# Window attention, ten surface-flow steps, then a residual convolution chain

A Trainium2 kernel in raw Bass, and a series of changes to it. Each change is traced through the code, then its result is given.

`build` runs `attention_stage`, `surface_stage` and `conv_chain` in turn, with the DRAM tensors `attended` and `flowed` between them. In `surface_stage` each of `TOTAL` units passes through software-pipelined slots: the tensor queue forms stencils in four PSUM tensors, the scalar queue copies, squares and takes `Ln` and `Exp`, and the vector queue clips and multiplies. The gpsimd queue adds tensors with accumulating DMAs: `q2` into `p2`, `Ha` and `m` into `Hc`, `B2` into `nK`, and `ds` into `u`. Most working buffers have two parities, and the hand-overs are semaphore counts, mostly one per unit from an engine and 16 per DMA. `conv_chain` loads groups into a ring of four slots on the sync queue, mixes and adds on vector, convolves on tensor, and stores `outs` from the scalar queue.

## The inputs

The reference program's inputs, by name, type and shape:

~~~text
x: float32 [4, 16, 512, 512]
L0_conv_pos_w: float32 [16, 1, 3, 3]
L0_conv_pos_b: float32 [16]
L0_conv_alpha1: float32 [1, 1, 16]
L0_conv_beta1: float32 [1, 1, 16]
L0_conv_color1: float32 [16, 16]
L0_conv_qkv_w: float32 [48, 16]
L0_conv_qkv_b: float32 [48]
L0_conv_proj_w: float32 [16, 16]
L0_conv_proj_b: float32 [16]
L0_conv_alpha2: float32 [1, 1, 16]
L0_conv_beta2: float32 [1, 1, 16]
L0_conv_color2: float32 [16, 16]
L0_conv_fc1_w: float32 [64, 16]
L0_conv_fc1_b: float32 [64]
L0_conv_fc2_w: float32 [16, 64]
L0_conv_fc2_b: float32 [16]
L1_conv_alpha_param: float32 []
L1_conv_beta_param: float32 []
L2_conv_w1: float32 [16, 16, 3, 3]
L2_conv_b1: float32 [16]
L2_conv_w2: float32 [16, 16, 3, 3]
L2_conv_b2: float32 [16]
L3_conv_w1: float32 [16, 16, 3, 3]
L3_conv_b1: float32 [16]
L3_conv_w2: float32 [16, 16, 3, 3]
L3_conv_b2: float32 [16]
~~~

## The kernel

This version passes the check below. Parts that the changes do not touch are left out, as marked.

~~~python
from contextlib import ExitStack
import concourse.bass as bass
from concourse import mybir
F32 = mybir.dt.float32
F32R = mybir.dt.float32r
ALU = mybir.AluOpType
ACT = mybir.ActivationFunctionType
AX = mybir.AxisListType
STEPS = 10
def attention_stage(nc, x, dst, wt, DST_PAD=2):
    P = 128
    B, C, HP, WP = x.shape
    H, W = HP - 2, WP - 2
    WS = 8
    N = WS * WS
    HEADS, HD = 2, C // 2
    WR = P // C
    WC = 8
    CW = WC * WS
    T = WC * N
    RG = WR // 2
    SROWS = WR * WS
    STRIPS, PAIRS = H // SROWS, W // (2 * CW)
    BODIES = B * STRIPS * PAIRS
    CHUNKS = 2 * BODIES
    with ExitStack() as ctx:
        def sb(n, shape):
            return ctx.enter_context(nc.sbuf_tensor("att_" + n, shape, F32))
        def sem(n):
            return ctx.enter_context(nc.semaphore("att_" + n))
        def psum(n, shape):
            return ctx.enter_context(nc.psum_tensor("att_" + n, shape, F32))
# ... lines 33 to 80 left out
        TURNS = [(1, 0), (0, 0), (0, 1), (1, 1), (3, 1), (2, 1), (3, 0), (2, 0)]
        def turned(i, rg, half):
            return i * 8 + TURNS.index((rg, half))
        STEPS_OF_CONV = 10
        TAPS = [(1, 1)] + [(dy, dx) for dy in range(3) for dx in range(3) if (dy, dx) != (1, 1)]
        def wait(eng, s, value):
            if not isinstance(value, int) or value > 0:
                eng.wait_ge(s, value)
# ... lines 89 to 97 left out
        def there(c):
            return not isinstance(c, int) or 0 <= c < CHUNKS
        def after(eng, *users):
            for s, c in users:
                if there(c):
                    eng.wait_ge(s, c + 1)
                    return
        block = ctx.enter_context(nc.Block())
        @block.sync
        def _(sp):
            for t, name in ((color, "color"), (qkv_raw, "qkv"), (fc1_raw, "fc1"), (w_proj, "proj"), (w_fc2, "fc2"),
                            (ident, "ident"), (vec, "vec"), (pick, "pick")):
                sp.dma_start(t[:], wt[name]).then_inc(w_in, 16)
            def place(k, n):
                return k // (STRIPS * n), (k // n) % STRIPS, k % n
            def load(i, par):
                b, s, c = place(i, 2 * PAIRS)
                wait(sp, conv_step, (i - 1) * STEPS_OF_CONV)
                for w in range(WR):
                    src = x[bass.ds(b, 1), :, bass.ds(s * SROWS + w * WS, WS + 2), bass.ds(c * CW, CW + 2)]
                    sp.dma_start(xin[w * C:(w + 1) * C, par, :, :], src.rearrange("a c r w -> (a c) r w")).then_inc(x_in[par], 16)
            def store(k, half):
                b, s, c = place(k, PAIRS)
                sp.wait_ge(row_copied, (k + 1) * 2)
                for w in range(WR):
                    to = dst[bass.ds(b, 1), :, bass.ds(s * SROWS + w * WS + DST_PAD, WS), bass.ds(c * (2 * CW), 2 * CW)]
                    sp.dma_start(to.rearrange("a c r w -> (a c) r w"),
                                 out_rows[w * C:(w + 1) * C, half, :, :]).then_inc(out_stored[half], 16)
            for i in range(7):
                load(i, i % 2)
            with sp.Fori(0, (BODIES - 4) // 2) as k:
                for half in range(2):
                    load(k * 4 + half * 2 + 7, 1)
                    store(k * 2 + half, half)
                    load(k * 4 + half * 2 + 8, 0)
            load(CHUNKS - 1, 1)
            for k in range(BODIES - 4, BODIES):
                store(k, k % 2)
            for half in range(2):
                sp.wait_ge(out_stored[half], 16 * WR * (BODIES // 2))
        @block.tensor
        def _(pe):
# ... lines 140 to 213 left out
            def query(i, par):
                if not there(i):
                    return
                pe.wait_ge(conv_step, (i + 1) * STEPS_OF_CONV)
                after(pe, (x2_done, i - 2), (q_split, i - 1))
                pe.matmul(ps_m[1], w_qkv[:, 0, :], xs[:, par, :], start=True, stop=True).then_inc(q_made, 1)
            def key(i, par):
                if not there(i):
                    return
                after(pe, (y_done, i - 3), (rec_made, i - 2), (k_split, i - 1))
                pe.matmul(ps_m[0], w_qkv[:, 1, :], xs[:, par, :], start=True, stop=True).then_inc(k_made, 1)
            def value(i, par):
                if not there(i):
# ... lines 227 to 244 left out
            def project(i):
                if not there(i):
                    return
                pe.wait_ge(o_done, i + 1)
                after(pe, (gelu_done[1], i - 1), (v_split, i))
                pe.matmul(ps_m[1], w_proj[:, :], o_sb[:, :], start=True, stop=True).then_inc(proj_made, 1)
            def slot(i, turn4):
                par = turn4 % 2
                o = 1 - par
                value(i - 1, o)
                turn(i - 1, 2, 1)
                scores(i, par, 0)
                fc1(i - 2, par, 0)
                values(i - 1, o, 0)
                turn(i - 1, 3, 0)
                fc1(i - 2, par, 1)
                turn(i - 1, 2, 0)
                scores(i, par, 1)
                sums(i - 1, o)
                turn(i, 1, 0)
                values(i - 1, o, 1)
                turn(i, 0, 0)
                project(i - 1)
                turn(i, 0, 1)
                fc2(i - 2, par)
                turn(i, 1, 1)
                query(i + 1, o)
                turn(i, 3, 1)
                key(i + 1, o)
            every_slot(pe, slot, 5)
        @block.scalar
        def _(act):
# ... lines 277 to 287 left out
            def exps(i, rg):
                if not there(i):
                    return
                act.wait_ge(sub_done[rg], i + 1)
                act.activation(pr[:, rg].rearrange("p a m -> p (a m)"), pr[:, rg].rearrange("p a m -> p (a m)"),
                               ACT.Exp).then_inc(exp_done[rg], 1)
# ... lines 294 to 322 left out
            def reciprocals(i):
# ... lines 324 to 326 left out
                wait(act, o_done, i)
                act.activation(rec[:, :], ps_m[0], ACT.Ln).then_inc(ln_done, 1)
                act.wait_ge(ln_done, i + 1)
                act.activation(rec[:, :], rec[:, :], ACT.Exp, scale=-1.0).then_inc(rec_made, 1)
            def gelu(i, par, p):
                if not there(i):
                    return
                act.wait_ge(f1_made[p], i + 1)
                wait(act, f2_made, i - 1)
                act.activation(hid[:, par, 2 * p:2 * p + 2].rearrange("p j t -> p (j t)"), ps_mm[:, :, :].rearrange("p j t -> p (j t)"),
                               ACT.Gelu, bias=b_fc1[:, 0:1]).then_inc(gelu_done[p], 1)
            def to_rows(i, turn4):
                if not there(i):
# ... lines 340 to 346 left out
            def slot(i, turn4):
                par = turn4 % 2
                o = 1 - par
                exps(i - 1, 2)
                move_t(i - 1, o, 0, 1)
                move_t(i - 1, o, 1, 1)
                split_q(i, par)
                move_t(i - 1, o, 3, 1)
                split_k(i, par)
                move_t(i - 1, o, 2, 1)
                split_v(i - 1, o)
                gelu(i - 2, par, 0)
                to_rows(i - 3, (turn4 - 3) % 4)
                move_t(i - 1, o, 3, 0)
                gelu(i - 2, par, 1)
                act.preload_act_table_set("natural_log_exp_and_others")
                move_t(i - 1, o, 2, 0)
                exps(i, 1)
                exps(i, 0)
                move_t(i, par, 1, 0)
                reciprocals(i - 1)
                exps(i, 3)
                move_t(i, par, 0, 0)
            every_slot(act, slot)
        @block.vector
        def _(dve):
# ... lines 373 to 379 left out
            dve.tensor_tensor(b_fc1[:, :], ps_mm[:, 0, 3:4], b_fc1_in, ALU.add)
            dve.tensor_tensor(b_qkv[:, :], ps_mm[:, 0, 0:3], b_qkv_in, ALU.add).then_inc(setup, 1)
            dve.wait_ge(setup, 3)
            dve.tensor_scalar(q_bias[:, :], q_scale, b_qkv[:, 0:1], None, ALU.mult)
            dve.tensor_scalar(k_bias[:, :], head_mask, b_qkv[:, 1:2], None, ALU.mult).then_inc(w_ready, 1)
            dve.wait_ge(w_made, 2)
            dve.tensor_tensor(b_out[:, :], ps_mm[:, 0, 4:5], b_proj, ALU.add).then_inc(w_ready, 1)
            dve.wait_ge(w_ready, 2)
            def conv(i, par, steps):
                if not there(i):
                    return
                for st in steps:
                    dy, dx = TAPS[st] if st < len(TAPS) else (1, 1)
                    view = xin[:, par, dy:dy + WS, dx:dx + CW]
                    if st == 0:
                        wait(dve, conv_step, i * STEPS_OF_CONV)
                        dve.wait_ge(x_in[par], (i + (2 - par)) * (8 * WR))
                        dve.tensor_scalar(acc[:, :, :], view, pos_w[:, 4:5], pos_b, ALU.mult, ALU.add).then_inc(conv_step, 1)
                        continue
                    dve.wait_ge(conv_step, i * STEPS_OF_CONV + st)
                    if st < len(TAPS):
                        w = pos_w[:, 3 * dy + dx:3 * dy + dx + 1]
                        dve.scalar_tensor_tensor(out=acc[:, :, :], in0=view, scalar=w, in1=acc[:, :, :],
                                                 op0=ALU.mult, op1=ALU.add).then_inc(conv_step, 1)
                    else:
                        wait(dve, x2_done, i - 1)
                        windows = [a.rearrange("p y (w x) -> p w y x", x=WS) for a in (acc[:, :, :], view)]
                        dve.tensor_tensor(xs[:, par, :].rearrange("p (w y x) -> p w y x", y=WS, x=WS), *windows,
                                          ALU.add).then_inc(conv_step, 1)
            def top(i, rg):
                if not there(i):
# ... lines 411 to 427 left out
            def residual(i, par):
                if not there(i):
                    return
                dve.wait_ge(proj_made, i + 1)
                wait(dve, y_done, i - 1)
                dve.scalar_tensor_tensor(out=x2[:, par, :], in0=ps_m[1], scalar=b_out[:, 0:1], in1=xs[:, par, :],
                                         op0=ALU.add, op1=ALU.add).then_inc(x2_done, 1)
            def finish(i, par):
                if not there(i):
                    return
                dve.wait_ge(f2_made, i + 1)
                wait(dve, row_copied, i)
                dve.scalar_tensor_tensor(out=y_sb[:, :], in0=ps_m[0], scalar=b_fc2, in1=x2[:, par, :],
                                         op0=ALU.add, op1=ALU.add).then_inc(y_done, 1)
            def slot(i, turn4):
                par = turn4 % 2
                o = 1 - par
                conv(i + 1, o, range(5, 7))
                top(i, 1)
                top(i, 0)
                top(i, 3)
                top(i, 2)
                divide(i - 1)
                conv(i + 1, o, range(7, 8))
                residual(i - 1, o)
                conv(i + 1, o, range(8, 10))
                finish(i - 2, par)
                conv(i + 2, par, range(0, 5))
            every_slot(dve, slot)
def attention_weights(a):
    import numpy as np
    C, WR, HID = 16, 8, 64
    f = np.float32
    def blocks(m):
        i, o = m.shape
        z = np.zeros((WR, i, WR, o), m.dtype)
        for r in range(WR):
            z[r, :, r, :] = m
        return z.reshape(WR * i, WR * o)
    def tile(v):
        return np.tile(np.asarray(v).reshape(-1), 128 // np.asarray(v).size).reshape(128, 1)
# ... lines 469 to 473 left out
    vec = np.concatenate(
        [np.tile(a["pos_w"].reshape(C, 9), (WR, 1)), tile(a["pos_b"]), tile(a["alpha1"]), tile(a["beta1"]), tile(a["alpha2"]),
# ... lines 476 to 490 left out
def surface_consts():
    import numpy as np
    R = 64
# ... lines 494 to 510 left out
    return np.tile(np.stack(mats, axis=1).astype(np.float32), (2, 1, 1))
def surface_stage(nc, x1, u10, mats, alpha_in, beta_in, STEPS):
    P = 128
    IMAGES, HP, W = x1.shape
    HALO = 2
    H = HP - 2 * HALO
    R = 64
    OWN = R - 2 * HALO
    KT = 4
    REST = H - 2 * KT * OWN - 2 * HALO
    BLOCK = REST + 2 * HALO
    GI = 8
    HI = GI // 2
    GROUPS = IMAGES // GI
    UNITS = HI * KT + 1
    FIRST = HI // 2
    REST_UNIT = FIRST * KT
    TOTAL = GROUPS * STEPS * UNITS
    NM = mats.shape[1]
    EPS = 1e-6
    DT = 0.01
    TAPS = {
# ... lines 533 to 538 left out
    ORDER = "BpAqC"
    TOP = [OWN * b for b in range(KT)]
    REST_TOP = TOP[-1] + OWN
    TOP += [REST_TOP + REST + OWN * b for b in range(KT)]
    OWNED = [(0 if b == 0 else HALO, R if b == 2 * KT - 1 else R - HALO) for b in range(2 * KT)]
    LOW, HIGH = slice(0, R), slice(R, P)
    TILES = [(0, LOW, LOW), (0, HIGH, HIGH), (1, LOW, HIGH), (1, HIGH, LOW)]
    HALVES = [(0, slice(0, P), slice(0, P)), (1, LOW, HIGH), (1, HIGH, LOW)]
    def unit0(j):
        return j * KT + (1 if j >= FIRST else 0)
    with ExitStack() as ctx:
        def sb(name, shape, dt=F32):
            return ctx.enter_context(nc.sbuf_tensor(name, shape, dt))
        def sem(name):
            return ctx.enter_context(nc.semaphore(name))
# ... lines 554 to 567 left out
        banks = [ctx.enter_context(nc.psum_tensor(f"surf_ps{i}", [P, 2, W], F32)) for i in range(4)]
# ... lines 569 to 580 left out
        k_made, k_clipped, h_scaled, h_clipped, s_done, s_clipped = (
            sem(n) for n in ("k_made", "k_clipped", "h_scaled", "h_clipped", "s_done", "s_clipped"))
        def here(unit):
            return not isinstance(unit, int) or 0 <= unit < TOTAL
        def wait(eng, s, value):
            if not isinstance(value, int) or value > 0:
                eng.wait_ge(s, value)
        def flat(ap):
            return ap.rearrange("p t w -> p (t w)")
        def buf(n, par):
            return flat(bufs[n][:, par])
        def both(pair, par):
            return pair[:, par].rearrange("p n t w -> p (n t w)")
        def bank(name):
            return banks["pABqC".index(name) % 4]
        block = ctx.enter_context(nc.Block())
        @block.sync
        def _(sp):
# ... lines 599 to 602 left out
            def landed(c):
                sp.wait_ge(moved, c)
                sp.sem_inc(batches, 1)
            def load_pair(g, j):
                for t in range(2):
                    img = g * GI + (j + t * HI)
                    for b in range(2 * KT):
                        sp.dma_start(u[R * (b % 2):R * (b % 2) + R, unit0(j) + b // 2, t, 2:W + 2],
                                     x1[bass.ds(img, 1), HALO + TOP[b]:HALO + TOP[b] + R, :].rearrange("a p w -> p (a w)")).then_inc(moved, 16)
            def load_rests(g):
                for t in range(2):
                    for j in range(HI):
                        img = g * GI + (j + t * HI)
                        sp.dma_start(u[j * BLOCK:(j + 1) * BLOCK, REST_UNIT, t, 2:W + 2],
                                     x1[bass.ds(img, 1), HALO + REST_TOP:HALO + REST_TOP + BLOCK, :].rearrange("a p w -> p (a w)")).then_inc(moved, 16)
            def store_pair(g, j):
                for t in range(2):
                    img = g * GI + (j + t * HI)
                    for b in range(2 * KT):
                        lo, hi = OWNED[b]
                        sp.dma_start(u10[bass.ds(img, 1), HALO + TOP[b] + lo:HALO + TOP[b] + hi, :].rearrange("a p w -> p (a w)"),
                                     u[R * (b % 2) + lo:R * (b % 2) + hi, unit0(j) + b // 2, t, 2:W + 2]).then_inc(moved, 16)
            def store_rests(g):
                for t in range(2):
                    for j in range(HI):
                        img = g * GI + (j + t * HI)
                        sp.dma_start(u10[bass.ds(img, 1), 2 * HALO + REST_TOP:2 * HALO + REST_TOP + REST, :].rearrange("a p w -> p (a w)"),
                                     u[j * BLOCK + HALO:(j + 1) * BLOCK - HALO, REST_UNIT, t, 2:W + 2]).then_inc(moved, 16)
            def edge_rows(j):
                a, b = unit0(j), unit0(j) + KT - 1
                sp.dma_start(u[0:1, a], u[1:2, a]).then_inc(moved, 16)
                sp.dma_start(u[P - 1:P, b], u[P - 2:P - 1, b]).then_inc(moved, 16)
                return 2
# ... lines 636 to 663 left out
            EX = 16 * (6 * HI + 4 * HI)
            STEP_A = REST_UNIT + 1
            def exchange(done, before):
# ... lines 667 to 681 left out
                sp.sem_inc(unit_ready, UNITS - STEP_A + 1)
            def boundary(g, done, before, load):
                c = before
                for j in range(HI):
# ... lines 686 to 706 left out
            BD = 16 * (2 * (loads_pair * HI + rests) + 2 * HI)
            GROUP_MOVES = (STEPS - 1) * EX + BD
# ... lines 709 to 718 left out
        def _(pe):
            pe.wait_ge(init_loaded, 48)
            def unit(n, k, first):
                pe.wait_ge(unit_ready, n + 1)
                for name in ORDER:
                    taps, ps = TAPS[name], bank(name)
                    if name == "C":
                        pe.wait_ge(copied["p"], n + 1)
                    elif not first:
                        pe.wait_ge(copied["C" if name == "p" else name], n)
                    pe.sem_inc(taps_begun, 1)
                    for i, (off, mat) in enumerate(taps):
                        for t, rows, out in TILES:
                            mm = pe.matmul(ps[out, t, :], matf[rows, mat, :], u[rows, k, t, off + 2:off + 2 + W],
                                           start=(i == 0), stop=(i == len(taps) - 1))
                    mm.then_inc(made[name], 1)
            for k in range(UNITS):
                unit(k, k, k == 0)
            for k in range(UNITS, 5 * UNITS):
                unit(k, k % UNITS, False)
            with pe.Fori(5 * UNITS, TOTAL, 5 * UNITS) as n:
                for k in range(5 * UNITS):
                    unit(n + k, k % UNITS, False)
        @block.scalar
        def _(act):
            act.preload_act_table_set("natural_log_exp_and_others")
            def slot(n, par):
                o = 1 - par
                if here(n):
                    act.wait_ge(made["p"], n + 1)
                    wait(act, pq_done, n - 1)
                    act.activation(buf("pc", par), flat(bank("p")[:, :, :]), ACT.Copy).then_inc(copied["p"], 1)
                    act.wait_ge(made["A"], n + 1)
                    wait(act, t1_done, n - 1)
                    wait(act, ac_done, n - 1)
                    act.activation(buf("Ac", par), flat(bank("A")[:, :, :]), ACT.Copy).then_inc(copied["A"], 1)
                    act.wait_ge(made["q"], n + 1)
                    act.activation(buf("qc", par), flat(bank("q")[:, :, :]), ACT.Copy).then_inc(copied["q"], 1)
                if here(n - 3):
                    act.wait_ge(pow_ln, n - 2)
                    act.activation(buf("rH", o), buf("rH", o), ACT.Exp, scale=-1.0).then_inc(rh_done, 1)
                if here(n):
                    act.wait_ge(made["B"], n + 1)
                    wait(act, m_done, n - 1)
                    wait(act, squared["B"], n - 1)
                    act.activation(buf("Bc", par), flat(bank("B")[:, :, :]), ACT.Copy).then_inc(copied["B"], 1)
                if here(n - 2):
                    act.wait_ge(g_sum, (n - 1) * 16)
                    wait(act, k_made, n - 3)
                    act.activation(buf("rK", par), buf("p2", par), ACT.Square, bias=1.0).then_inc(den_squared, 1)
                    act.wait_ge(den_squared, n - 1)
                    act.activation(buf("rK", par), buf("rK", par), ACT.Ln, bias=EPS).then_inc(den_ln, 1)
                    wait(act, s_done, n - 3)
                    act.activation(buf("rH", par), buf("p2", par), ACT.Ln, bias=1.0 + EPS).then_inc(g_ln, 1)
                if here(n):
                    act.wait_ge(made["C"], n + 1)
                    wait(act, t2_done, n - 1)
                    act.activation(buf("Cc", par), flat(bank("C")[:, :, :]), ACT.Copy).then_inc(copied["C"], 1)
                if here(n - 2):
                    act.wait_ge(g_ln, n - 1)
                    act.activation(buf("rH", par), buf("rH", par), ACT.Exp, scale=1.5).then_inc(g_pow, 1)
                    act.wait_ge(den_ln, n - 1)
                    act.activation(buf("rK", par), buf("rK", par), ACT.Exp, scale=-1.0).then_inc(rk_done, 1)
                if here(n):
                    act.wait_ge(clipped["pq"], n + 1)
                    act.activation(both(p2q2, par), both(pq, par), ACT.Square).then_inc(squared["pq"], 1)
                if here(n - 1):
                    act.wait_ge(clipped["B"], n)
                    wait(act, k_made, n - 2)
                    act.activation(buf("B2", o), buf("Bc", o), ACT.Square).then_inc(squared["B"], 1)
                if here(n - 2):
                    act.wait_ge(g_pow, n - 1)
                    act.activation(buf("rH", par), buf("rH", par), ACT.Ln, bias=EPS, scale=2.0).then_inc(pow_ln, 1)
            for n in range(4):
                slot(n, n % 2)
            with act.Fori(4, TOTAL - 2, 2) as n:
                slot(n, 0)
                slot(n + 1, 1)
            for n in range(TOTAL - 2, TOTAL + 3):
                slot(n, n % 2)
        @block.gpsimd
        def _(pool):
            def slot(n, par):
                o = 1 - par
                if here(n - 1):
                    pool.wait_ge(t12_done, n * 16)
                    pool.wait_ge(m_done, n)
                    wait(pool, numh, (n - 1) * 16)
                    pool.sem_inc(sums_begun, 1)
                    pool.dma_start(buf("Hc", o), buf("m", o), accum_op=ALU.add).then_inc(numh, 16)
                if here(n):
                    pool.wait_ge(t2_done, n + 1)
                    pool.wait_ge(squared["pq"], n + 1)
                    wait(pool, g_sum, n * 16)
                    pool.sem_inc(sums_begun, 1)
                    pool.dma_start(buf("p2", par), buf("q2", par), accum_op=ALU.add).then_inc(g_sum, 16)
                    pool.wait_ge(t1_done, n + 1)
                    wait(pool, t12_done, n * 16)
                    pool.sem_inc(sums_begun, 1)
                    pool.dma_start(buf("Hc", par), buf("Ha", par), accum_op=ALU.add).then_inc(t12_done, 16)
                    pool.wait_ge(ac_done, n + 1)
                    pool.wait_ge(squared["B"], n + 1)
                    wait(pool, numk, n * 16)
                    pool.sem_inc(sums_begun, 1)
                    pool.dma_start(buf("nK", par), buf("B2", par), accum_op=ALU.add).then_inc(numk, 16)
                if here(n - 2):
                    pool.wait_ge(s_clipped, n - 1)
                    wait(pool, u_added, (n - 2) * 48)
                    pool.sem_inc(sums_begun, 1)
                    k, ds = bass.ds((n - 2) % UNITS, 1), bufs["ds"][:, par]
                    for t, rows, found in HALVES:
                        pool.dma_start(u[rows, k, t, 2:W + 2].rearrange("p a w -> p (a w)"), ds[found, t, :], accum_op=ALU.add).then_inc(u_added, 16)
            for n in range(4):
                slot(n, n % 2)
            with pool.Fori(4, TOTAL - 2, 2) as n:
                slot(n, 0)
                slot(n + 1, 1)
            for n in range(TOTAL - 2, TOTAL + 2):
                slot(n, n % 2)
        @block.vector
        def _(dve):
            for c in (0, W + 2):
                dve.memset(u[:, :, :, c:c + 2].rearrange("p k t w -> p (k t) w"), 0.0).then_inc(init_set, 1)
            dve.wait_ge(init_set, 2)
            dve.sem_inc(init_done, 1)
            dve.wait_ge(init_loaded, 48)
            dve.scalar_tensor_tensor(out=absab[:, :], in0=ab[:, :], scalar=-1.0, in1=ab[:, :], op0=ALU.mult, op1=ALU.max).then_inc(init_set, 1)
            dve.wait_ge(init_set, 3)
            CLIP = (10.0, -10.0, ALU.min, ALU.max)
            def slot(n, par):
# ... lines 849 to 852 left out
                if here(n - 3):
                    dve.wait_ge(h_scaled, n - 2)
                    dve.tensor_scalar(buf("rH", o), buf("rH", o), clip_h[:, 0:1], clip_h[:, 1:2], ALU.min, ALU.max).then_inc(h_clipped, 1)
                if here(n):
                    dve.wait_ge(copied["p"], n + 1)
                    dve.wait_ge(copied["q"], n + 1)
                    dve.tensor_scalar(both(pq, par), both(pq, par), *CLIP).then_inc(clipped["pq"], 1)
                if here(n - 3):
                    dve.wait_ge(k_clipped, n - 2)
                    dve.wait_ge(h_clipped, n - 2)
                    wait(dve, u_added, (n - 4) * 48)
                    dve.scalar_tensor_tensor(out=buf("ds", o), in0=buf("nK", o), scalar=minus_alpha, in1=buf("rH", o),
                                             op0=ALU.mult, op1=ALU.add).then_inc(s_done, 1)
                if here(n - 1):
                    dve.wait_ge(clipped["A"], n)
                    dve.wait_ge(clipped["C"], n)
                    wait(dve, s_done, n - 2)
                    dve.scalar_tensor_tensor(out=buf("nK", o), in0=buf("Ac", o), scalar=-1.0, in1=buf("Cc", o),
                                             op0=ALU.mult, op1=ALU.mult).then_inc(ac_done, 1)
                    dve.wait_ge(pq_done, n)
                    dve.wait_ge(clipped["B"], n)
                    dve.tensor_tensor(buf("m", o), buf("m", o), buf("Bc", o), ALU.mult).then_inc(m_done, 1)
                if here(n):
                    dve.wait_ge(copied["C"], n + 1)
                    dve.tensor_scalar(buf("Cc", par), buf("Cc", par), *CLIP).then_inc(clipped["C"], 1)
                    dve.wait_ge(squared["pq"], n + 1)
                    dve.wait_ge(clipped["A"], n + 1)
                    wait(dve, t12_done, (n - 1) * 16)
                    dve.scalar_tensor_tensor(out=buf("Ha", par), in0=buf("q2", par), scalar=1.0, in1=buf("Ac", par),
                                             op0=ALU.add, op1=ALU.mult).then_inc(t1_done, 1)
                    dve.wait_ge(copied["B"], n + 1)
                    dve.tensor_scalar(buf("Bc", par), buf("Bc", par), *CLIP).then_inc(clipped["B"], 1)
                if here(n - 3):
                    dve.wait_ge(s_done, n - 2)
                    dve.tensor_scalar(buf("ds", o), buf("ds", o), DT, -DT, ALU.min, ALU.max).then_inc(s_clipped, 1)
                if here(n - 2):
                    dve.wait_ge(rk_done, n - 1)
                    dve.wait_ge(numk, (n - 1) * 16)
                    dve.tensor_tensor(buf("nK", par), buf("nK", par), buf("rK", par), ALU.mult).then_inc(k_made, 1)
                    dve.wait_ge(rh_done, n - 1)
                    dve.wait_ge(numh, (n - 1) * 16)
                    dve.scalar_tensor_tensor(out=buf("rH", par), in0=buf("Hc", par), scalar=beta, in1=buf("rH", par),
                                             op0=ALU.mult, op1=ALU.mult).then_inc(h_scaled, 1)
                if here(n - 4):
                    dve.wait_ge(u_added, (n - 3) * 48)
                    uv = u[:, bass.ds((n - 4) % UNITS, 1), :, 2:W + 2].rearrange("p a t w -> p (a t) w")
                    dve.tensor_scalar(uv[:, :, 0:W:W - 1], uv[:, :, 1:W - 1:W - 3], 1.0, None, ALU.mult).then_inc(updated, 1)
                if here(n):
                    dve.wait_ge(clipped["C"], n + 1)
                    wait(dve, h_scaled, n - 1)
                    dve.scalar_tensor_tensor(out=buf("Hc", par), in0=buf("p2", par), scalar=1.0, in1=buf("Cc", par),
                                             op0=ALU.add, op1=ALU.mult).then_inc(t2_done, 1)
                    dve.wait_ge(clipped["pq"], n + 1)
                    wait(dve, numh, (n - 1) * 16)
                    dve.scalar_tensor_tensor(out=buf("m", par), in0=buf("pc", par), scalar=-2.0, in1=buf("qc", par),
                                             op0=ALU.mult, op1=ALU.mult).then_inc(pq_done, 1)
                if here(n - 2):
                    dve.wait_ge(k_made, n - 1)
                    dve.tensor_scalar(buf("nK", par), buf("nK", par), 5.0, -5.0, ALU.min, ALU.max).then_inc(k_clipped, 1)
            for i, v in enumerate((-DT, DT)):
                dve.tensor_scalar(dt_ab[:, i:i + 1], absab[:, i:i + 1], v, None, ALU.mult).then_inc(init_set, 1)
# ... lines 914 to 924 left out
PAIRS_A_GROUP = 4
TAPS_X = 3
def conv_chain(nc, src, mix_with, dst, weights, bias, edge):
    P = 128
    Q = 32
    B, C, HP, W = src.shape
    PAD = (HP - dst.shape[2]) // 2
    G4 = PAIRS_A_GROUP
    GROUPS = dst.shape[2] // (2 * G4)
    LAST = GROUPS
    RING = 4 * G4
    LOADS = 16 * 2 * B
    with ExitStack() as ctx:
        def sb(n, shape):
            return ctx.enter_context(nc.sbuf_tensor("chain_" + n, shape, F32))
        def sem(n):
            return ctx.enter_context(nc.semaphore("chain_" + n))
        w_sb = sb("w", [P, 4, 2, TAPS_X, Q])
        b_sb = sb("b", [P, 4])
        e_sb = sb("e", [P, 6])
        us = sb("us", [P, 4, G4, W])
        xs = sb("xs", [P, 4, G4, W])
        image = sb("image", [P, RING, W + 2])
        hidden = sb("hidden", [P, 2, B, W + 2])
        middle = sb("middle", [P, RING, W + 2])
        deep = sb("deep", [P, 2, B, W + 2])
        outs = sb("outs", [P, 2, G4, W])
        ps = [ctx.enter_context(nc.psum_tensor(f"chain_ps{k}", [P, 4, W], F32)) for k in range(2)]
        w_in, padded = sem("w_in"), sem("padded")
        loaded = [sem(f"loaded{k}") for k in range(4)]
        scaled, mix_done = sem("scaled"), sem("mix_done")
        taps_begun = sem("taps_begun")
        c1_made, c2_begun, c2_made = sem("c1_made"), sem("c2_begun"), sem("c2_made")
        c3_made, c4_begun, c4_made = sem("c3_made"), sem("c4_begun"), sem("c4_made")
        hidden_done, middle_done, deep_done, out_done = (
            sem(n) for n in ("hidden_done", "middle_done", "deep_done", "out_done"))
        stored = [sem(f"stored{k}") for k in range(2)]
        def wait(eng, s, value):
            if not isinstance(value, int) or value > 0:
                eng.wait_ge(s, value)
        def there(m):
            return not isinstance(m, int) or 0 <= m <= LAST
        def first(m):
            return isinstance(m, int) and m == 0
        def final(m):
            return isinstance(m, int) and m == LAST
        def every_cycle(eng, cycle):
            for t in range(-1, 4):
                cycle(t, t % 4)
            with eng.Fori(4, LAST - 7, 4) as t:
                for k in range(4):
                    cycle(t + k, k)
            for t in range(LAST - 4, LAST + 3):
                cycle(t, t % 4)
        def outs_of(m):
            return range(1, G4) if first(m) else range(1) if final(m) else range(G4)
        block = ctx.enter_context(nc.Block())
        @block.sync
        def _(sp):
            sp.dma_start(w_sb[:], weights).then_inc(w_in, 16)
            sp.dma_start(b_sb[:, :], bias).then_inc(w_in, 16)
            sp.dma_start(e_sb[:, :], edge).then_inc(w_in, 16)
            def load(t, r):
                if isinstance(t, int) and not 0 <= t < GROUPS:
                    return
                wait(sp, mix_done, t - 3)
                for to, of in ((us, src), (xs, mix_with)):
                    for b in range(B):
                        for s in range(2):
                            rows = of[b, :, bass.ds(t * (2 * G4) + (PAD + s), 2 * G4 - 1), :]
                            sp.dma_start(to[Q * b + C * s:Q * b + C * s + C, r], rows[:, 0:2 * G4 - 1:2, :]).then_inc(loaded[r], 16)
            for t in range(3):
                load(t, t)
            every_cycle(sp, lambda t, r: load(t + 4, r))
        @block.tensor
        def _(pe):
            pe.wait_ge(w_in, 48)
            pe.wait_ge(padded, 4)
            def across(m, conv, to, ring, shift, made):
                pe.sem_inc(taps_begun, 1)
                for half in range(2):
                    for dx in range(TAPS_X):
                        for q in range(1 if final(m) else G4):
                            if (first(m) and q == 0 and half == 0) or (final(m) and half == 1):
                                continue
                            lone = (first(m) and q == 0) or final(m)
# ... lines 1011 to 1014 left out
                mm.then_inc(made, 1)
            def along(m, par, conv, to, rows, half, made):
                pe.sem_inc(taps_begun, 1)
                for dx in range(TAPS_X):
# ... lines 1019 to 1025 left out
            def conv1(m, r):
                if not there(m):
                    return
                pe.wait_ge(mix_done, GROUPS if final(m) else m + 1)
                wait(pe, middle_done, m)
                across(m, 0, ps[0], image, G4 * r, c1_made)
# ... lines 1032 to 1040 left out
            def conv3(m, r):
                if not there(m):
                    return
                pe.wait_ge(middle_done, LAST + 1 if final(m) else m + 2)
                wait(pe, out_done, m)
                across(m, 2, ps[1], middle, G4 * r + 1, c3_made)
            def conv4(m, r, half):
# ... lines 1048 to 1052 left out
                else:
                    pe.wait_ge(c4_begun, m + 1)
                    along(m, r % 2, 3, ps[1], deep, 1, c4_made)
            def cycle(t, r):
                conv2(t, r, 0)
                conv3(t - 2, (r - 2) % 4)
                conv2(t, r, 1)
                conv4(t - 2, (r - 2) % 4, 0)
                conv1(t + 1, (r + 1) % 4)
                conv4(t - 2, (r - 2) % 4, 1)
            every_cycle(pe, cycle)
        @block.scalar
        def _(act):
            act.wait_ge(w_in, 48)
            act.wait_ge(padded, 4)
            def relu(m, par, conv, of, to):
                if first(m) or final(m):
                    e, n = (3 * (conv // 2) + (0 if first(m) else 1), P if first(m) else Q)
                    mask = 2 if first(m) else 5
                    return act.activation(to[0:n, par, :, 1:W + 1], of[0:n, :, :], ACT.Relu,
                                          bias=e_sb[0:n, e:e + 1], scale=e_sb[0:n, mask:mask + 1])
                return act.activation(to[:, par, :, 1:W + 1], of[:, :, :], ACT.Relu, bias=b_sb[:, conv:conv + 1])
            def hide(m, r):
                if not there(m):
                    return
                act.wait_ge(c1_made, m + 1)
                relu(m, r % 2, 0, ps[0], hidden).then_inc(hidden_done, 1)
            def deepen(m, r):
                if not there(m):
                    return
                act.wait_ge(c3_made, m + 1)
                relu(m, r % 2, 2, ps[1], deep).then_inc(deep_done, 1)
            def store(m, r):
                if not there(m):
                    return
                act.wait_ge(out_done, m + 1)
                n, k = len(outs_of(m)), outs_of(m)[0]
                for b in range(B):
                    for s in range(2):
                        rows = dst[b, :, bass.ds(m * (2 * G4) + (2 * k - 2 + s), 2 * n - 1), :]
                        act.dma_start(rows[:, 0:2 * n - 1:2, :],
                                      outs[Q * b + C * s:Q * b + C * s + C, r % 2, k:k + n]).then_inc(stored[r % 2], 16)
            def cycle(t, r):
                store(t - 3, (r - 3) % 4)
                deepen(t - 2, (r - 2) % 4)
                hide(t + 1, (r + 1) % 4)
            every_cycle(act, cycle)
            store(LAST, LAST % 4)
            for k in range(2):
                act.wait_ge(stored[k], LOADS * ((LAST - k) // 2 + 1))
        @block.vector
        def _(dve):
            for a in (image, middle):
                dve.memset(a[:, :, 0:W + 2:W + 1], 0.0).then_inc(padded, 1)
            for a in (hidden, deep):
                dve.memset(a[:, :, :, 0:W + 2:W + 1].rearrange("p k b w -> p (k b) w"), 0.0).then_inc(padded, 1)
            dve.wait_ge(padded, 4)
            dve.wait_ge(w_in, 48)
            def mix(t, r):
                if isinstance(t, int) and not 0 <= t < GROUPS:
                    return
                dve.wait_ge(loaded[r], (t + (4 - r)) * (LOADS // 2))
                dve.tensor_scalar(xs[:, r], xs[:, r], 0.3, None, ALU.mult).then_inc(scaled, 1)
                dve.wait_ge(scaled, t + 1)
                wait(dve, c1_made, t - 2)
                dve.scalar_tensor_tensor(out=image[:, G4 * r:G4 * r + G4, 1:W + 1], in0=us[:, r], scalar=0.7, in1=xs[:, r],
                                         op0=ALU.mult, op1=ALU.add).then_inc(mix_done, 1)
            def add_image(m, r):
                if not there(m):
                    return
                dve.wait_ge(c2_made, m + 1)
                dve.wait_ge(mix_done, GROUPS if final(m) else m + 1)
                lo, hi = outs_of(m)[0], outs_of(m)[-1] + 1
                cuts = [lo, 1, hi] if r == 0 and lo == 0 and hi > 1 else [lo, hi]
                for a, b in zip(cuts, cuts[1:]):
                    s = (G4 * r + a - 1) % RING
                    last = dve.scalar_tensor_tensor(out=middle[:, G4 * r + a:G4 * r + b, 1:W + 1], in0=ps[0][:, a:b, :],
                                                    scalar=b_sb[:, 1:2], in1=image[:, s:s + b - a, 1:W + 1], op0=ALU.add, op1=ALU.add)
                last.then_inc(middle_done, 1)
            def add_middle(m, r):
                if not there(m):
                    return
                dve.wait_ge(c4_made, m + 1)
                dve.wait_ge(middle_done, m + 1)
                wait(dve, stored[r % 2], (m - r % 2) * (LOADS // 2))
                a, b = outs_of(m)[0], outs_of(m)[-1] + 1
                dve.scalar_tensor_tensor(out=outs[:, r % 2, a:b, :], in0=ps[1][:, a:b, :], scalar=b_sb[:, 3:4],
                                         in1=middle[:, G4 * r + a:G4 * r + b, 1:W + 1], op0=ALU.add, op1=ALU.add).then_inc(out_done, 1)
            mix(0, 0)
            def cycle(t, r):
                add_middle(t - 3, (r - 3) % 4)
                mix(t + 2, (r + 2) % 4)
                add_image(t, r)
            every_cycle(dve, cycle)
            add_middle(LAST, LAST % 4)
def chain_weights(ws):
    import numpy as np
    C = ws[0].shape[0]
# ... lines 1151 to 1158 left out
    return np.tile(m.reshape(2 * C, len(ws), 2, TAPS_X, 2 * C), (4, 1, 1, 1, 1))
def chain_biases(bs):
    import numpy as np
    return np.stack([np.tile(b, 8) for b in bs], axis=1)
def chain_edges(bs):
# ... lines 1164 to 1168 left out
    for b, own in ((bs[0], top), (bs[2], bottom)):
        cols += [np.where(top, np.tile(b, 8), 0), np.where(bottom, np.tile(b, 8), 0), np.where(own, one, 0)]
    return np.stack(cols, axis=1).astype(bs[0].dtype)
def build(nc, ins, out):
    B, C, H, W = out.shape
    def scratch(name):
        return nc.dram_tensor(name, (B, C, H + 4, W), F32, kind="Internal").ap()
    attended, flowed = (scratch(n) for n in ("attended", "flowed"))
    attention_stage(nc, ins["x"], attended, {n[4:]: ins[n] for n in ins if n.startswith("att_")})
    def images(a):
        return a.rearrange("b c h w -> (b c) h w")
    surface_stage(nc, images(attended), images(flowed), ins["surf_mats"], ins["alpha"], ins["beta"], STEPS)
    conv_chain(nc, flowed, attended, out, ins["chain_w"], ins["chain_b"], ins["chain_edge"])
def kernel(**inputs):
# ... lines 1183 to 1200 left out
    ins = {n: nc.dram_tensor("in_" + n, a.shape, F32, kind="ExternalInput").ap() for n, a in arrays.items()}
    out = nc.dram_tensor("out_0", given["x"].shape, F32, kind="ExternalOutput").ap()
# ... lines 1203 to 1206 left out
~~~

## The check

Each version is built for the chip and then run in the instruction-level simulator with its race detector on. The run must end, and the outputs must be finite and agree with the reference within bounds. A version can fail by a data race (a PSUM bank conflict among them), a semaphore race, a deadlock, NaN or inf, wrong values, a read of memory that it has not written, or a refusal by the build. The simulator fills memory that was never written with NaN and refuses most reads of bytes that still belong to an earlier tile.

## Change 1, to the kernel above

~~~diff
--- before.py
+++ after.py
@@ -769,7 +769,7 @@
                     act.wait_ge(den_squared, n - 1)
                     act.activation(buf("rK", par), buf("rK", par), ACT.Ln, bias=EPS).then_inc(den_ln, 1)
                     wait(act, s_done, n - 3)
-                    act.activation(buf("rH", par), buf("p2", par), ACT.Ln, bias=1.0 + EPS).then_inc(g_ln, 1)
+                    act.activation(buf("rH", par), buf("q2", par), ACT.Ln, bias=1.0 + EPS).then_inc(g_ln, 1)
                 if here(n):
                     act.wait_ge(made["C"], n + 1)
                     wait(act, t2_done, n - 1)
@@ -800,6 +800,25 @@
         def _(pool):
             def slot(n, par):
                 o = 1 - par
+                if here(n - 1):
+                    pool.wait_ge(ac_done, n)
+                    pool.wait_ge(squared["B"], n)
+                    wait(pool, numk, (n - 1) * 16)
+                    pool.sem_inc(sums_begun, 1)
+                    pool.dma_start(buf("nK", o), buf("B2", o), accum_op=ALU.add).then_inc(numk, 16)
+                if here(n):
+                    pool.wait_ge(squared["pq"], n + 1)
+                    pool.wait_ge(t1_done, n + 1)
+                    wait(pool, g_sum, n * 16)
+                    pool.sem_inc(sums_begun, 1)
+                    pool.dma_start(buf("q2", par), buf("p2", par), accum_op=ALU.add).then_inc(g_sum, 16)
+                if here(n - 3):
+                    pool.wait_ge(s_clipped, n - 2)
+                    wait(pool, u_added, (n - 3) * 48)
+                    pool.sem_inc(sums_begun, 1)
+                    k, ds = bass.ds((n - 3) % UNITS, 1), bufs["ds"][:, o]
+                    for t, rows, found in HALVES:
+                        pool.dma_start(u[rows, k, t, 2:W + 2].rearrange("p a w -> p (a w)"), ds[found, t, :], accum_op=ALU.add).then_inc(u_added, 16)
                 if here(n - 1):
                     pool.wait_ge(t12_done, n * 16)
                     pool.wait_ge(m_done, n)
~~~

The change adds three blocks of accumulating DMAs at the head of the gpsimd `slot`, keeping the existing ones, and makes the `Ln` into `rH` read `q2` in place of `p2`. Two things are to be checked: whether the increments of `numk`, `g_sum` and `u_added` per unit match every count waited for, and whether `p2` and `q2` each hold the sum of squares when `den_squared` and `g_ln` read them.

At the head, `pool.dma_start(buf("q2", par), buf("p2", par), accum_op=ALU.add)` adds 16 to `g_sum`, and the kept `pool.dma_start(buf("p2", par), buf("q2", par), accum_op=ALU.add)` adds 16 more. Both follow `wait(pool, g_sum, n * 16)`, which counts 16 per unit against 32 issued. `numk` likewise gets 32 against steps of 16, and `u_added` 96 against 48.

In slot 0 the helper `wait` emits nothing for a value of 0, and the blocks for `n - 1` and `n - 3` are skipped. Between the two DMAs stand only waits for `t2_done` and `squared["pq"]`, which the vector and scalar queues raise without the first DMA. The Trainium skill's page "DMA: Bandwidth & Descriptors" states that a shared queue does not order a DMA's read after an earlier one's write. The second DMA reads `q2` while the first may still be writing it: a data race.

Even in order, `p2` would hold its own square twice when `den_squared` reads it. The doubled add into `nK` first occurs at slot 1, so the `q2` race is met first.

Verdict: it fails with a data race.

Result: the version failed with a data race.

~~~text
RaceCondition: Single-core race (core 0)
READ(surf_p2q2) without proper synchronization with prior op WRITE(surf_p2q2) that updates g_sum to 16, but this READ only waited on g_sum >= 0. Both are SDMA packets (numbered per (queue, engine) ring, over the whole run, in the order their producers registered them): prior is packets on SWDGE queue 0 (qPoolDynamic) engines 0,1,2,3,4,5,6,7,8,9,10,11,12,13,14,15 (#0 on engine 0); current is packets on SWDGE queue 0 (qPoolDynamic) engines 0,1,2,3,4,5,6,7,8,9,10,11,12,13,14,15 (#1 on engine 0): same ring (engine 0), but no packet from #0 up to (not including) #1 carries DMB, and a bit on the lat [cut]
[cut]
~~~

## Change 2, to the kernel above

~~~diff
--- before.py
+++ after.py
@@ -765,11 +765,11 @@
                 if here(n - 2):
                     act.wait_ge(g_sum, (n - 1) * 16)
                     wait(act, k_made, n - 3)
-                    act.activation(buf("rK", par), buf("p2", par), ACT.Square, bias=1.0).then_inc(den_squared, 1)
+                    act.activation(buf("rK", par), buf("q2", par), ACT.Square, bias=1.0).then_inc(den_squared, 1)
                     act.wait_ge(den_squared, n - 1)
                     act.activation(buf("rK", par), buf("rK", par), ACT.Ln, bias=EPS).then_inc(den_ln, 1)
                     wait(act, s_done, n - 3)
-                    act.activation(buf("rH", par), buf("p2", par), ACT.Ln, bias=1.0 + EPS).then_inc(g_ln, 1)
+                    act.activation(buf("rH", par), buf("q2", par), ACT.Ln, bias=1.0 + EPS).then_inc(g_ln, 1)
                 if here(n):
                     act.wait_ge(made["C"], n + 1)
                     wait(act, t2_done, n - 1)
@@ -801,39 +801,42 @@
             def slot(n, par):
                 o = 1 - par
                 if here(n - 1):
+                    pool.wait_ge(ac_done, n)
+                    pool.wait_ge(squared["B"], n)
+                    wait(pool, numk, (n - 1) * 16)
+                    pool.sem_inc(sums_begun, 1)
+                    pool.dma_start(buf("nK", o), buf("B2", o), accum_op=ALU.add).then_inc(numk, 16)
+                if here(n):
+                    pool.wait_ge(squared["pq"], n + 1)
+                    pool.wait_ge(t1_done, n + 1)
+                    wait(pool, g_sum, n * 16)
+                    pool.sem_inc(sums_begun, 1)
+                    pool.dma_start(buf("q2", par), buf("p2", par), accum_op=ALU.add).then_inc(g_sum, 16)
+                if here(n - 3):
+                    pool.wait_ge(s_clipped, n - 2)
+                    wait(pool, u_added, (n - 3) * 48)
+                    pool.sem_inc(sums_begun, 1)
+                    k, ds = bass.ds((n - 3) % UNITS, 1), bufs["ds"][:, o]
+                    for t, rows, found in HALVES:
+                        pool.dma_start(u[rows, k, t, 2:W + 2].rearrange("p a w -> p (a w)"), ds[found, t, :], accum_op=ALU.add).then_inc(u_added, 16)
+                if here(n - 1):
                     pool.wait_ge(t12_done, n * 16)
                     pool.wait_ge(m_done, n)
                     wait(pool, numh, (n - 1) * 16)
                     pool.sem_inc(sums_begun, 1)
                     pool.dma_start(buf("Hc", o), buf("m", o), accum_op=ALU.add).then_inc(numh, 16)
                 if here(n):
+                    pool.wait_ge(t1_done, n + 1)
                     pool.wait_ge(t2_done, n + 1)
-                    pool.wait_ge(squared["pq"], n + 1)
-                    wait(pool, g_sum, n * 16)
-                    pool.sem_inc(sums_begun, 1)
-                    pool.dma_start(buf("p2", par), buf("q2", par), accum_op=ALU.add).then_inc(g_sum, 16)
-                    pool.wait_ge(t1_done, n + 1)
                     wait(pool, t12_done, n * 16)
                     pool.sem_inc(sums_begun, 1)
                     pool.dma_start(buf("Hc", par), buf("Ha", par), accum_op=ALU.add).then_inc(t12_done, 16)
-                    pool.wait_ge(ac_done, n + 1)
-                    pool.wait_ge(squared["B"], n + 1)
-                    wait(pool, numk, n * 16)
-                    pool.sem_inc(sums_begun, 1)
-                    pool.dma_start(buf("nK", par), buf("B2", par), accum_op=ALU.add).then_inc(numk, 16)
-                if here(n - 2):
-                    pool.wait_ge(s_clipped, n - 1)
-                    wait(pool, u_added, (n - 2) * 48)
-                    pool.sem_inc(sums_begun, 1)
-                    k, ds = bass.ds((n - 2) % UNITS, 1), bufs["ds"][:, par]
-                    for t, rows, found in HALVES:
-                        pool.dma_start(u[rows, k, t, 2:W + 2].rearrange("p a w -> p (a w)"), ds[found, t, :], accum_op=ALU.add).then_inc(u_added, 16)
             for n in range(4):
                 slot(n, n % 2)
             with pool.Fori(4, TOTAL - 2, 2) as n:
                 slot(n, 0)
                 slot(n + 1, 1)
-            for n in range(TOTAL - 2, TOTAL + 2):
+            for n in range(TOTAL - 2, TOTAL + 3):
                 slot(n, n % 2)
         @block.vector
         def _(dve):
~~~

The change reorders the gpsimd accumulations, runs those into `nK` and `u` one slot later, and forms the sum of squares in `q2`, which both scalar reads now take. Two things are to be checked: whether every read of the plain square in `q2` is over before the `g_sum` DMA writes it, and whether the new order of waits in the gpsimd `slot` forms no cycle with the vector `slot`.

The plain square in `q2` is read by the vector op that writes `Ha` and raises `t1_done`. The add into `q2` follows `pool.wait_ge(squared["pq"], n + 1)` and `pool.wait_ge(t1_done, n + 1)`, so that read is over. The plain read of `p2` for `Hc` can overlap only the DMA's read, and the scalar queue's next square into that parity follows `wait(act, t2_done, n - 1)`. Both scalar reads follow `act.wait_ge(g_sum, (n - 1) * 16)`, one full DMA per unit, and see the sum.

Vector slot n waits for `numk` and `numh` of unit n - 2 and `u_added` of unit n - 4, all issued in gpsimd slot n - 1, and for `t12_done` of unit n - 2 from slot n - 2. Gpsimd slot n - 1 needs `ac_done` and `m_done` of unit n - 2, `t1_done` of unit n - 1 and `s_clipped` of unit n - 4, all made in vector slot n - 1. The scalar queue's one gpsimd wait in slot n is `g_sum` of unit n - 2, from gpsimd slot n - 2. Gpsimd thus waits on its own slot number or an earlier one, while vector and scalar wait on earlier gpsimd slots, so no cycle forms. The range to `TOTAL + 3` reaches slot `TOTAL + 2`, which adds the last unit's `ds`.

Verdict: it passes the check.

Result: the version passed the check.

## Change 3, on top of change 2

~~~diff
--- before.py
+++ after.py
@@ -954,7 +954,7 @@
         outs = sb("outs", [P, 2, G4, W])
         ps = [ctx.enter_context(nc.psum_tensor(f"chain_ps{k}", [P, 4, W], F32)) for k in range(2)]
         w_in, padded = sem("w_in"), sem("padded")
-        loaded = [sem(f"loaded{k}") for k in range(4)]
+        loaded = [[sem(f"{n}_loaded{k}") for k in range(4)] for n in ("u", "x")]
         scaled, mix_done = sem("scaled"), sem("mix_done")
         taps_begun = sem("taps_begun")
         c1_made, c2_begun, c2_made = sem("c1_made"), sem("c2_begun"), sem("c2_made")
@@ -987,18 +987,38 @@
             sp.dma_start(w_sb[:], weights).then_inc(w_in, 16)
             sp.dma_start(b_sb[:, :], bias).then_inc(w_in, 16)
             sp.dma_start(e_sb[:, :], edge).then_inc(w_in, 16)
-            def load(t, r):
+            def load(t, r, pieces):
                 if isinstance(t, int) and not 0 <= t < GROUPS:
                     return
-                wait(sp, mix_done, t - 3)
-                for to, of in ((us, src), (xs, mix_with)):
-                    for b in range(B):
-                        for s in range(2):
-                            rows = of[b, :, bass.ds(t * (2 * G4) + (PAD + s), 2 * G4 - 1), :]
-                            sp.dma_start(to[Q * b + C * s:Q * b + C * s + C, r], rows[:, 0:2 * G4 - 1:2, :]).then_inc(loaded[r], 16)
+                if pieces[0] == 0:
+                    wait(sp, mix_done, t - 3)
+                for k in pieces:
+                    if k >= 2:
+                        sp.wait_ge(loaded[k % 2][r], (t - r) * (LOADS // 4) + 16 * (k // 2))
+                    (to, of), b, s = ((us, src), (xs, mix_with))[k % 2], k // 4, k // 2 % 2
+                    rows = of[b, :, bass.ds(t * (2 * G4) + (PAD + s), 2 * G4 - 1), :]
+                    sp.dma_start(to[Q * b + C * s:Q * b + C * s + C, r], rows[:, 0:2 * G4 - 1:2, :]).then_inc(loaded[k % 2][r], 16)
+            def store(m, r, pieces):
+                if not there(m):
+                    return
+                if pieces[0] == 0:
+                    sp.wait_ge(out_done, m + 1)
+                n, k0 = len(outs_of(m)), outs_of(m)[0]
+                for k in pieces:
+                    b, s = k // 2, k % 2
+                    rows = dst[b, :, bass.ds(m * (2 * G4) + (2 * k0 - 2 + s), 2 * n - 1), :]
+                    sp.dma_start(rows[:, 0:2 * n - 1:2, :],
+                                 outs[Q * b + C * s:Q * b + C * s + C, r % 2, k0:k0 + n]).then_inc(stored[r % 2], 16)
+            def cycle(t, r):
+                for k in range(8):
+                    load(t + 4, r, range(2 * k, 2 * k + 2))
+                    store(t - 3, (r - 3) % 4, range(k, k + 1))
             for t in range(3):
-                load(t, t)
-            every_cycle(sp, lambda t, r: load(t + 4, r))
+                load(t, t, range(16))
+            every_cycle(sp, cycle)
+            store(LAST, LAST % 4, range(8))
+            for k in range(2):
+                sp.wait_ge(stored[k], LOADS * ((LAST - k) // 2 + 1))
         @block.tensor
         def _(pe):
             pe.wait_ge(w_in, 48)
@@ -1085,24 +1105,10 @@
                     return
                 act.wait_ge(c3_made, m + 1)
                 relu(m, r % 2, 2, ps[1], deep).then_inc(deep_done, 1)
-            def store(m, r):
-                if not there(m):
-                    return
-                act.wait_ge(out_done, m + 1)
-                n, k = len(outs_of(m)), outs_of(m)[0]
-                for b in range(B):
-                    for s in range(2):
-                        rows = dst[b, :, bass.ds(m * (2 * G4) + (2 * k - 2 + s), 2 * n - 1), :]
-                        act.dma_start(rows[:, 0:2 * n - 1:2, :],
-                                      outs[Q * b + C * s:Q * b + C * s + C, r % 2, k:k + n]).then_inc(stored[r % 2], 16)
             def cycle(t, r):
-                store(t - 3, (r - 3) % 4)
                 deepen(t - 2, (r - 2) % 4)
                 hide(t + 1, (r + 1) % 4)
             every_cycle(act, cycle)
-            store(LAST, LAST % 4)
-            for k in range(2):
-                act.wait_ge(stored[k], LOADS * ((LAST - k) // 2 + 1))
         @block.vector
         def _(dve):
             for a in (image, middle):
@@ -1114,9 +1120,10 @@
             def mix(t, r):
                 if isinstance(t, int) and not 0 <= t < GROUPS:
                     return
-                dve.wait_ge(loaded[r], (t + (4 - r)) * (LOADS // 2))
+                dve.wait_ge(loaded[1][r], (t + (4 - r)) * (LOADS // 4))
                 dve.tensor_scalar(xs[:, r], xs[:, r], 0.3, None, ALU.mult).then_inc(scaled, 1)
                 dve.wait_ge(scaled, t + 1)
+                dve.wait_ge(loaded[0][r], (t + (4 - r)) * (LOADS // 4))
                 wait(dve, c1_made, t - 2)
                 dve.scalar_tensor_tensor(out=image[:, G4 * r:G4 * r + G4, 1:W + 1], in0=us[:, r], scalar=0.7, in1=xs[:, r],
                                          op0=ALU.mult, op1=ALU.add).then_inc(mix_done, 1)
~~~

The change moves `store` from the scalar queue to the sync queue, interleaves it with paced pieces of `load`, and splits `loaded` into one semaphore set for `us` and one for `xs`. Two things are to be checked: whether the `mix_done` and `out_done` waits in the sync `cycle` can always be met in that order, and whether each `loaded` count guarantees that the pieces it stands for have landed.

In sync `cycle` t, the load of group t + 4 waits for the `mix` of group t, which vector runs in its cycle t - 2. `store` waits for `out_done` of group t - 3, from `add_middle`, the first call of vector cycle t. To get there vector needs loads up to group t + 1, issued in sync cycle t - 3, and `stored` for group t - 5, issued in sync cycle t - 2. Both lie behind the sync queue, so the two waits can always be met in that order.

A load has 16 pieces, and `k % 2` gives eight to each set, or 128 increments. `LOADS // 4` is 32 with B = 4, so `(t + (4 - r)) * (LOADS // 4)` is 128 per round: all eight. Before piece k >= 2, sync waits for `16 * (k // 2)` above the round's base, which is every earlier piece of that set. One DMA at most is in flight per semaphore, and each count names its pieces. Pieces 0 and 1 follow the slot's previous `mix`, which waited for both sets in full.

Verdict: it passes the check.

Result: the version passed the check.
